# A change to a kernel

A Trainium2 kernel in raw Bass. Each change is traced through the code before it is run; then its result is given, and at the end why.

## The inputs

From the reference program:

~~~python
kernel_name = 'mk_seq_postln_d2_jaxref_r8_4fcd9f'
~~~

The reference program's inputs, by name, type and shape:

~~~text
L0_attn_x: float32 [4, 512, 128]
L0_attn_W_qkv: float32 [384, 128]
L0_attn_W_out: float32 [128, 128]
L0_ffn_shared_w1: float32 [512, 128]
L0_ffn_shared_w2: float32 [128, 512]
L0_ffn_experts_w1: float32 [8, 512, 128]
L0_ffn_experts_w2: float32 [8, 128, 512]
L0_ffn_gate_w: float32 [8, 128]
L1_attn_norm_w: float32 [128]
L1_attn_W_in: float32 [128, 512]
L1_attn_conv_w: float32 [256, 1, 4]
L1_attn_W_x: float32 [256, 96]
L1_attn_W_dt: float32 [64, 256]
L1_attn_b_dt: float32 [256]
L1_attn_A_log: float32 [256, 16]
L1_attn_D_param: float32 [256]
L1_attn_W_out: float32 [256, 128]
L1_ffn_w_router: float32 [128, 8]
L1_ffn_w_gate: float32 [8, 128, 512]
L1_ffn_w_up: float32 [8, 128, 512]
L1_ffn_w_down: float32 [8, 512, 128]
L1_ffn_ws_gate: float32 [128, 512]
L1_ffn_ws_up: float32 [128, 512]
L1_ffn_ws_down: float32 [512, 128]
~~~

## The kernel

This version passes the check below. Parts that the changes do not touch are left out, as marked.

~~~python
import numpy as np
import concourse.bass as bass
from concourse import mybir
from contextlib import ExitStack, contextmanager
F32 = mybir.dt.float32
BF16 = mybir.dt.bfloat16
I32 = mybir.dt.int32
U32 = mybir.dt.uint32
ALU = mybir.AluOpType
ACT = mybir.ActivationFunctionType
AXX = mybir.AxisListType.X
ds = bass.ds
P = 128
D = 128
NB = 4
S = 512
QT = S // P
T = NB * S
NT = T // P
NE = 8
HID = 512
HB = HID // P
ROUTED = (2 * T + NE * (P - 1)) // P
SLOTS = NT + ROUTED
ROWS = ROUTED * P
CLEAR = 3
XW = D + 2
BACK = 4 * T
# ... lines 29 to 34 left out
LN_EPS = 1e-5
RMS_EPS = 1e-6
SCALE = float(D) ** -0.5
NEVER = -3.0e38
class Steps:
    def __init__(self, eng, sem):
        self.eng, self.sem, self.n, self.marks = eng, sem, 0, 0
    def mark(self, ins):
        ins.then_inc(self.sem, 1)
        self.n = self.n + 1
        self.marks += 1
    def link(self, ins):
        self.mark(ins)
        self.eng.wait_ge(self.sem, self.n)
    @contextmanager
    def loop(self, lo, hi, per):
        base, before = self.n, self.marks
        with self.eng.Fori(0, hi - lo) as i:
# ... lines 53 to 58 left out
        self.sem, self.base = sem, base
    def at(self, n):
        return self.sem, n + self.base
def build(nc, a, out):
    ctx = ExitStack()
    with ctx:
# ... lines 65 to 69 left out
        xn_rows = nc.dram_tensor("xn_rows", (T, D), F32).ap()
        y_shared = nc.dram_tensor("y_shared", (T, D), F32).ap()
        y_choice = nc.dram_tensor("y_choice", (2 * T, D), F32).ap()
# ... lines 73 to 75 left out
        before = sb("before", [P, P])
        wq = sb("wq", [P, D]); wk = sb("wk", [P, D]); wv = sb("wv", [P, D]); woT = sb("woT", [P, D])
        wqk = sb("wqk", [P, D]); wvo = sb("wvo", [P, D])
        gate = [sb(f"gate{l}", [P, NE]) for l in range(2)]
        w1 = sb("w1", [P, (NE + 1) * HID])
# ... lines 81 to 94 left out
        w_out = sb("w_out", [P, EH, D])
        diag = sb("diag", [P, EH * KC, P])
        sel = sb("sel", [3 * BC, BC * P], BF16)
        normed = sb("normed", [P, QT, D])
        normT = sb("normT", [P, S])
        pre = sb("pre", [P, QT, D])
# ... lines 101 to 104 left out
        half = sb("half", [P, NT])
        eps = sb("eps", [P, 2, NT])
        logits = sb("logits", [P, NT, NE])
        rank8 = sb("rank8", [P, NE]); rank8i = sb("rank8i", [P, NE], I32)
        slot_row = sb("slot_row", [P, ROUTED]); slot_rowi = sb("slot_rowi", [P, ROUTED], I32)
# ... lines 110 to 115 left out
        gates = [sb(f"gates{k}", [P, NT]) for k in range(2)]
# ... lines 117 to 121 left out
        slot_ef = sb("slot_ef", [P, ROUTED])
        slot_m = sb("slot_m", [P, SLOTS])
        token = sb("token", [P, NT]); tokeni = sb("tokeni", [P, NT], I32)
        dest = sb("dest", [P, SLOTS], U32); choice = sb("choice", [P, SLOTS])
        slot_e = sb("slot_e", [P, SLOTS], I32)
        xin = [sb(f"xin{k}", [P, XW]) for k in range(4)]
        xT = [sb(f"xT{k}", [P, P]) for k in range(2)]
        wide = sb("wide", [P, 8 * HID])
        th, ga, hs, hT = ([wide[:, (2 * j + k) * HID:(2 * j + k + 1) * HID] for k in range(2)] for j in range(4))
        yout = [sb(f"yout{k}", [P, D]) for k in range(4)]
        work = sb("work", [P, 12 * 1024])
        def area(at, *shape):
            n = int(np.prod(shape))
            v = work[:, at:at + n]
            if len(shape) == 2:
                v = v.rearrange("p (a b) -> p a b", a=shape[0])
            return v
        past = area(11792, ROUTED, NE)
        xb = area(0, QT, D)
        xbT = area(512, S)
        qmT = area(1024, S)
        v_all = area(1536, T)
        probs = area(3584, QT, S)
# ... lines 145 to 153 stand in the diff
        u1 = area(4352, EH, S); u2 = area(5376, EH, S); u3 = area(6400, EH, S)
        delta = area(7424, EH, S); du = area(8448, EH, S)
        ssq = area(12032, NT); rms = area(12032 + NT, NT)
        res = area(9472, S)
        dA = [area(9984 + 1024 * k, EH, S) for k in range(2)]
        st, hc = ([wide[:, (2 * j + k) * EH * S:(2 * j + k + 1) * EH * S].rearrange("p (h t) -> p h t", h=EH)
                   for k in range(2)] for j in range(2))
        def halves_in(w, at):
            return w[:, at:at + EH * S].rearrange("p (h t) -> p h t", h=EH)
        dbu = [halves_in(w1, k * EH * S) for k in range(2)]
        yg = halves_in(w1, 2 * EH * S); one_w = halves_in(w1, 3 * EH * S)
        cc = [w2[:, k * S:(k + 1) * S] for k in range(2)]
        dts = w2[0:DTR, 2 * S:3 * S]
        hc += [halves_in(w2, (4 + k * EH) * S) for k in range(2)]
        d_diag = [wq, wk]
        hi = sb("hi", [3 * BC, S], BF16); mid = sb("mid", [3 * BC, S], BF16)
        parts = sb("parts", [3 * BC, S], BF16)
        ps = ctx.enter_context(nc.psum_tensor("ps", [P, 8, 512], F32))
        def bank(k, n=512):
            return ps[:, k, 0:n]
        def tile_of(ap, t):
            return ap[:, ds(t * D, D)]
        def x_tile(t):
            return x_all[:, ds(t * XW, D)]
        def x_seq(b):
            return x_all[:, ds(b * QT * XW, QT * XW)].rearrange("p (q w) -> p q w", w=XW)[:, :, 0:D]
        def tiles(ap):
            return ap.rearrange("p (q d) -> p q d", d=D)
        def layers(name, per_layer):
            s = sem(name)
            return [Share(s, l * per_layer) for l in range(2)]
# ... lines 185 to 187 left out
        zero_set = sem("zero_set"); xs_zeroed = sem("xs_zeroed")
        consts = sem("consts"); diag_set = sem("diag_set")
        w_ps = sem("w_ps"); w_set = sem("w_set")
        pool_step = sem("pool_step"); dve_step = sem("dve_step"); act_step = sem("act_step")
# ... lines 192 to 195 left out
        stats_set = layers("stats_set", NB); rstd_set = layers("rstd_set", NB)
        normed_set = layers("normed_set", NB); kept = layers("kept", NB)
        xs_stored = layers("xs_stored", 16 * NB)
        nT_ps = layers("nT_ps", NB); nT_set = layers("nT_set", NB)
        logit_ps = layers("logit_ps", NB); logits_set = layers("logits_set", NB)
        mask_set = layers("mask_set", 1); count_ps = layers("count_ps", 1)
        counts_taken = layers("counts_taken", 1)
        gap_set = layers("gap_set", 1); egap_set = layers("egap_set", 1)
        rows_set = layers("rows_set", 2); scattered = layers("scattered", 16 * 2 * NT)
        xin_loaded_ = [layers(f"xin_loaded{k}", 16 * fills(k)) for k in range(4)]
        xin_loaded = [[r[l] for r in xin_loaded_] for l in range(2)]
        x_ps = layers("x_ps", SLOTS); xT_set = layers("xT_set", SLOTS)
        h_ps = layers("h_ps", SLOTS); th_set = layers("th_set", SLOTS)
        hs_set = layers("hs_set", SLOTS); hT_ps = layers("hT_ps", SLOTS)
        hT_set = layers("hT_set", SLOTS); y_ps = layers("y_ps", SLOTS)
        yout_set = layers("yout_set", SLOTS)
        ys_stored_ = [layers(f"ys_stored{k}", 16 * NT // 4) for k in range(4)]
        ys_sent_ = [layers(f"ys_sent{k}", 16 * (fills(k) - NT // 4)) for k in range(4)]
        ys_sent = [[r[l] for r in ys_sent_] for l in range(2)]
        ys_stored = [[r[l] for r in ys_stored_] for l in range(2)]
# ... lines 216 to 223 stand in the diff
        conv_ps = sem("conv_ps"); conv_th = sem("conv_th"); z_th = sem("z_th"); xa_set = sem("xa_set")
        zs_set = sem("zs_set"); dtl_ps = sem("dtl_ps"); bc_ps = sem("bc_ps"); dts_set = sem("dts_set"); hi_set = sem("hi_set")
        parts_set = sem("parts_set"); dl_ps = sem("dl_ps"); soft_abs = sem("soft_abs"); soft_exp = sem("soft_exp")
        soft_ln = sem("soft_ln"); soft_fix = sem("soft_fix"); du_set = sem("du_set"); delta_set = sem("delta_set")
        b_ps = sem("b_ps"); c_ps = sem("c_ps"); dA_set = sem("dA_set"); cc_set = sem("cc_set")
        dbu_set = sem("dbu_set"); st_set = sem("st_set"); hc_set = sem("hc_set"); y_sum = sem("y_sum")
        yg_set = sem("yg_set"); o_ps = sem("o_ps"); o_added = sem("o_added")
        block = ctx.enter_context(nc.Block())
        LOOP_LO = NT + 4 + 1
        LOOP_TRIPS = (SLOTS - 2 - LOOP_LO) // 4
        COUNT_STEP, EGAP_STEP = -1, 1
        def slot_steps(loop, step):
            for i in range(-2, LOOP_LO):
                step(0, i)
            with loop as m:
                for k in range(4):
                    step(m, LOOP_LO + k)
# ... lines 241 to 246 stand in the diff
        def wait_pos(eng, s, value):
            if isinstance(value, int) and value <= 0:
                return
            eng.wait_ge(*s.at(value))
        @block.sync
        def _(sp):
            def load_seq(b):
                if not isinstance(b, int):
                    sp.wait_ge(xbT_ps, b)
                sp.dma_start(xb, a["x"][ds(b * S, S), :].rearrange("(q p) d -> p q d", p=P)).then_inc(xb_loaded, 16)
            def load_weights(done, *pairs):
                for dst, name in pairs:
                    sp.dma_start(dst[:], a[name]).then_inc(done, 16)
            load_seq(0)
            load_weights(ld_att, (wq, "wq"), (wk, "wk"), (wv, "wv"), (woT, "woT"))
            load_weights(ld_gate, (gate[0], "gate0"), (gate[1], "gate1"))
            sp.dma_start(x_all[:].rearrange("p (t w) -> p t w", w=XW)[:, :, 0:D],
                         a["x"].rearrange("(t p) d -> p t d", p=P)).then_inc(ld_x, 16)
            with sp.Fori(1, NB) as b:
                load_seq(b)
            load_weights(ld_ss, (norm_w, "norm_w"), (w_in, "w_in"), (conv, "conv"), (w_dtl, "w_dtl"), (w_bc3, "w_bc3"),
                         (w_dt, "w_dt"), (b_dt, "b_dt"), (a_log, "a_log"), (d_par, "d_par"), (w_out, "w_out"))
            def moe(l):
                def keep_rows(b):
                    sp.wait_ge(*normed_set[l].at(b + 1))
                    sp.dma_start(xn_rows[ds(b * S, S), :].rearrange("(q p) d -> p q d", p=P),
# ... lines 273 to 277 left out
                def load_own(i, k):
                    load(i, k, xn_rows[ds(i * P, P), :], D)
                def load_routed(i, k):
                    load(i, k, xs[l][ds((i - NT) * P, P), :], XW)
                with sp.Fori(0, NB - 1) as b:
# ... lines 283 to 288 left out
                with sp.Fori(0, (NT - 4) // 4) as m:
# ... lines 290 to 292 left out
                trips = ROUTED // 4
                with sp.Fori(0, trips) as m:
# ... lines 295 to 301 left out
                for b in range(NB):
                    if b >= 2:
                        sp.wait_ge(*gathered[l][b % 2].at(b // 2 * 48))
                    for dst, src in ((shared, y_shared[b * S:(b + 1) * S, :]), (y_k[0], y_choice[b * S:(b + 1) * S, :]),
                                     (y_k[1], y_choice[T + b * S:T + (b + 1) * S, :])):
                        sp.dma_start(tiles(dst[:, b * S:(b + 1) * S]), src.rearrange("(q p) d -> p q d", p=P))\
                            .then_inc(gathered[l][b % 2].sem, 16)
# ... lines 309 to 311 left out
            with sp.Fori(0, NB) as b:
                sp.wait_ge(*layer_out[1].at(b + 1))
                sp.dma_start(out[ds(b * S, S), :].rearrange("(q p) d -> p q d", p=P),
                             x_seq(b)).then_inc(out_stored, 16)
            sp.wait_ge(out_stored, 16 * NB)
        @block.tensor
        def _(pe):
# ... lines 319 to 346 left out
            def attend(b, first, final):
# ... lines 348 to 353 left out
                def turn(q):
                    pe.wait_ge(probs_set, b * QT + (q + 1))
                    if q > 0 or not first:
# ... lines 357 to 360 left out
                def context(q):
                    pe.wait_ge(pT_set, b * QT + (q + 1))
                    if q == 0 and not first:
                        pe.wait_ge(ctx_added, b)
                    for k in range(QT):
                        last = mm_(ps[:, 4, q * P:(q + 1) * P], pT[q % 2][:, k * P:(k + 1) * P],
                                   tile_of(v_all, b * QT + k), start=(k == 0), stop=(k == QT - 1))
# ... lines 368 to 373 left out
                if not first:
# ... lines 375 to 378 left out
            with pe.Fori(1, NB - 1) as b:
# ... lines 380 to 382 left out
            def moe(l):
                wa, wb, wc = ((w1, None, w2), (wg, wu, wd))[l]
# ... lines 385 to 394 left out
                def expert_of(i, k):
# ... lines 396 to 400 left out
                    if k not in expert:
                        expert[k] = pe.value_load(slot_e[0:1, ds(i, 1)], min_val=0, max_val=NE * HID)
                    return expert[k]
                def step(m, k):
# ... lines 405 to 410 left out
                    if valid(x):
# ... lines 412 to 414 left out
                        tr(bank(0, P), xin[q][:, 0:D], ident[:, :]).then_inc(x_ps[l].sem, 1)
                    if valid(h):
# ... lines 417 to 420 left out
                        last = mm_(bank(hbank[0] + p), xT[p][:, :], wa[:, ds(e, HID)], start=True, stop=True)
                        if wb is not None:
                            last = mm_(bank(hbank[1] + p), xT[p][:, :], wb[:, ds(e, HID)], start=True, stop=True)
# ... lines 424 to 433 left out
                    if valid(y):
# ... lines 435 to 438 left out
                        for j in range(HB):
                            last = mm_(bank(1, D), hT[p][:, j * P:(j + 1) * P], wc[:, ds(e + j * D, D)],
                                       start=(j == 0), stop=(j == HB - 1))
                        last.then_inc(y_ps[l].sem, 1)
                slot_steps(pe.Fori(0, LOOP_TRIPS), step)
# ... lines 444 to 457 left out
            def convolve(x, h, taps):
                if taps[0] == 0:
                    pe.wait_ge(xi_set, x * EH + (h + 1))
                for k in taps:
                    last = mm_(bank(5 - h), diag[:, h * KC + k, :], xi[:, h, k:k + S], start=(k == 0), stop=(k == KC - 1))
# ... lines 463 to 566 left out
            with pe.Fori(1, NB - 1) as b:
# ... lines 568 to 577 left out
        def _(act):
            A = nc.scalar.activation
            steps = Steps(act, act_step)
            def cp(dst, src, **kw):
                return A(dst, src, ACT.Copy, **kw)
# ... lines 583 to 589 left out
            def values(b):
                act.wait_ge(v_ps, b + 1)
                cp(v_all[:, ds(b * S, S)], bank(6)).then_inc(v_set, 1)
# ... lines 593 to 595 left out
            def attend(b, first, final):
                def soften(q):
                    act.wait_ge(nmax_set, b * QT + (q + 1))
                    A(probs[:, q, :], bank(q), ACT.Exp, bias=nmx[:, q:q + 1], scale=SCALE,
                      accum_out=rs[:, q:q + 1]).then_inc(probs_set, 1)
# ... lines 601 to 610 left out
                if not first:
# ... lines 612 to 615 left out
            act.dma_start(w1[:], a["w1"]).then_inc(ld_f0, 16)
            with act.Fori(1, NB - 1) as b:
# ... lines 618 to 621 left out
            def moe(l):
                def exp_gaps():
                    act.wait_ge(*gap_set[l].at(1))
                    A(egap[:, :], gap[:, :], ACT.Exp).then_inc(egap_set[l].sem, 1)
                    if l:
                        act.wait_ge(*gap_set[l].at(2))
                        A(sc[:, :, :], l2[:, :, :], ACT.Exp).then_inc(egap_set[l].sem, 1)
                def step(m, k):
# ... lines 630 to 632 left out
                        exp_gaps()
                    if valid(h):
                        p = (k + 1) % 2
                        act.wait_ge(*h_ps[l].at(h + 1))
                        wait_pos(act, hs_set[l], h - 1)
                        A(th[p], bank(4 + p), ACT.Tanh, scale=0.5).then_inc(th_set[l].sem, 1)
                    if valid(t):
                        p = k % 2
                        act.wait_ge(*hT_ps[l].at(t + 1))
                        wait_pos(act, y_ps[l], t - 1)
                        cp(hT[p], bank(2 + p)).then_inc(hT_set[l].sem, 1)
                    if valid(y):
                        q = (k - 1) % 4
                        act.wait_ge(*y_ps[l].at(y + 1))
                        if isinstance(y, int) and y < NT + 4:
                            wait_pos(act, ys_stored[l][q], y // 4 * 16)
                        else:
                            wait_pos(act, ys_sent[l][q], (m + ((k - 1) // 4 - NT // 4)) * 16)
                        A(yout[q][:, :], bank(1, D), ACT.Copy, scale=0.5).then_inc(yout_set[l].sem, 1)
                        if isinstance(y, int) and y < NT:
# ... lines 653 to 667 stand in the diff
            def scale_rows(x):
                for q in range(QT):
                    last = A(xn[:, q, :], x_tile(x * QT + q), ACT.Copy, scale=rms[:, ds(x * QT + q, 1)])
                last.then_inc(xn_set, 1)
            def take_xnT(x):
                act.wait_ge(xn_ps, x + 1)
                A(xnT, bank(5), ACT.Copy, scale=norm_w[:, 0:1]).then_inc(xnT_set, 1)
            def take_xi(x):
                for h in range(EH):
                    act.wait_ge(xi_ps, x * EH + (h + 1))
                    cp(xi[:, h, KC - 1:KC - 1 + S], bank(5 - h)).then_inc(xi_set, 1)
            def tanh_conv(x, h):
                act.wait_ge(conv_ps, x * EH + (h + 1))
                A(u1[:, h, :], bank(5 - h), ACT.Tanh).then_inc(conv_th, 1)
            def take_dt_low(x):
                act.wait_ge(dtl_ps, x + 1)
                cp(dts, ps[0:DTR, 5, :]).then_inc(dts_set, 1)
            def soft_parts(x):
                act.wait_ge(dl_ps, x + 1)
                act.wait_ge(xa_set, x * EH + EH)
                for h in range(EH):
                    steps.mark(A(u1[:, h, :], bank(4 + h), ACT.Abs, bias=b_dt[:, h:h + 1]))
                for h in range(EH):
                    last = A(u3[:, h, :], bank(4 + h), ACT.Relu, bias=b_dt[:, h:h + 1])
                last.then_inc(soft_abs, 1)
                act.wait_ge(act_step, steps.n)
                A(u2, u1, ACT.Exp, scale=-1.0).then_inc(soft_exp, 1)
# ... lines 695 to 697 left out
            def soft_log(x):
                act.wait_ge(soft_exp, x + 1)
                A(u1, u2, ACT.Ln, bias=1.0).then_inc(soft_ln, 1)
            def tanh_z(b):
                for h in range(EH):
                    act.wait_ge(z_ps, b * EH + (h + 1))
                    A(u2[:, h, :], bank(3 + h), ACT.Tanh, scale=0.5).then_inc(z_th, 1)
            def keep(b):
                act.wait_ge(*normed_set[1].at(b + 1))
                cp(x_seq(b), normed[:, :, :]).then_inc(kept[1].sem, 1)
            def decay(n, j):
                if not isinstance(n, int) or n >= 2:
                    act.wait_ge(st_set, n - 1)
                for h in range(EH):
                    lo = 1 if h else 0
                    last = A(dA[j % 2][:, h, lo:S], delta[:, h, lo:S], ACT.Exp, scale=a_neg[:, j + h * NS:j + h * NS + 1])
# ... lines 714 to 719 left out
            def states(b, after, before):
                act.wait_ge(delta_set, b + 1)
                decay(b * NS, 0)
                for j in range(NS):
# ... lines 724 to 729 left out
                        tanh_z(b)
                    if after:
                        if j == 7:
                            keep(b - 1)
                        if j == 8:
                            router(1, b - 1, 3)
                    if before:
                        if j == 1:
                            take_xnT(b + 1)
                        if j == 3:
                            take_xi(b + 1)
                        if j == 5:
                            tanh_conv(b + 1, 0)
                        if j == 7:
                            tanh_conv(b + 1, 1)
                        if j == 9:
                            take_dt_low(b + 1)
                        if j == 10:
                            soft_parts(b + 1)
                        if j == 12:
# ... lines 750 to 765 stand in the diff
            states(NB - 1, True, False)
            router(1, NB - 1, 3)
            keep(NB - 1)
            moe(1)
        @block.vector
        def _(dve):
            V = nc.vector
            steps = Steps(dve, dve_step)
            link = steps.link
            def take_qm(b):
                dve.wait_ge(qm_ps, b + 1)
                V.tensor_copy(qmT, bank(5)).then_inc(qmT_set, 1)
            def take_logits(l, b, k=6):
                dve.wait_ge(*logit_ps[l].at(b + 1))
                V.tensor_copy(logits[:].rearrange("p t e -> p (t e)")[:, ds(b * QT * NE, QT * NE)],
                              ps[:, k, 0:QT * NE]).then_inc(logits_set[l].sem, 1)
            def norm_stats(done):
                for q in range(QT):
                    steps.mark(V.bn_stats(stats[:, q, :], pre[:, q, :]))
                dve.wait_ge(dve_step, steps.n)
                V.tensor_copy(stats_n[:, :], stats[:, :, 0])
                for q in range(QT - 1):
                    V.bn_aggr(mv[:, q, :], stats[:, q, :])
                done(V.bn_aggr(mv[:, QT - 1, :], stats[:, QT - 1, :]))
            NORM_STEPS = QT
            def norm_apply(l, b):
                dve.wait_ge(*rstd_set[l].at(b + 1))
                for q in range(QT):
                    last = V.tensor_scalar(normed[:, q, :], pre[:, q, :], mv[:, q, 0:1], rstd[:, q:q + 1],
                                           ALU.subtract, ALU.mult)
# ... lines 796 to 799 left out
            def attend_norm(b):
                dve.wait_ge(ctx_ps, b * QT + QT)
                for q in range(QT):
                    last = V.scalar_tensor_tensor(out=pre[:, q, :], in0=ps[:, 4, q * P:(q + 1) * P],
                                                  scalar=rinv[:, q:q + 1], in1=x_tile(b * QT + q),
                                                  op0=ALU.mult, op1=ALU.add)
# ... lines 806 to 810 left out
            def attend(b, first, final):
                for q in range(QT):
                    dve.wait_ge(scores_ps, b * QT + (q + 1))
                    link(V.reduce_max(mx[:, q:q + 1], bank(q), AXX))
                    V.tensor_scalar(nmx[:, q:q + 1], mx[:, q:q + 1], -SCALE, None, ALU.mult).then_inc(nmax_set, 1)
                if not final:
                    take_qm(b + 1)
                if not first:
# ... lines 819 to 822 left out
                link(V.reciprocal(rinv, rs))
# ... lines 824 to 826 left out
            with steps.loop(1, NB - 1, QT + 1 + ATT_NORM) as b:
# ... lines 828 to 838 left out
            link(V.tensor_scalar(token[:, :], token[:, :], -1.0 / T, float(BACK // T), ALU.mult, ALU.add))
            x_words = x_all[:].rearrange("p (t w) -> p t w", w=XW)[:, :, D:XW]
            def moe(l):
# ... lines 842 to 846 left out
                def routing():
                    dve.wait_ge(*logits_set[l].at(NB))
                    src = logits
                    for k in range(2):
                        link(V.reduce_max(mm[k][:, :], src[:, :, :], AXX))
                        link(V.tensor_tensor(eq[:, :, :], src[:, :, :], over_e(mm[k][:, :]), ALU.is_equal))
                        link(V.tensor_tensor(sc[:, :, :], eq[:, :, :], over_t(rank8[:, :]), ALU.mult))
                        link(V.reduce_max(ms[k][:, :], sc[:, :, :], AXX))
                        link(V.tensor_tensor(oh[k][:, :, :], sc[:, :, :], over_e(ms[k][:, :]), ALU.is_equal))
                        if k == 0:
                            link(V.scalar_tensor_tensor(out=l2[:, :, :].rearrange("p t e -> p (t e)"),
                                                        in0=oh[0][:, :, :].rearrange("p t e -> p (t e)"), scalar=NEVER,
                                                        in1=logits[:, :, :].rearrange("p t e -> p (t e)"),
                                                        op0=ALU.mult, op1=ALU.add))
                            src = l2
                        yield
                    V.tensor_tensor(mask[:, :, :], oh[0][:, :, :], oh[1][:, :, :], ALU.add).then_inc(mask_set[l].sem, 1)
# ... lines 864 to 874 left out
                    link(V.tensor_tensor_scan(incl[:, :, :].rearrange(flat), carry[:, :, :].rearrange(flat),
                                              tot[:, :, :].rearrange(flat), 0.0, ALU.mult, ALU.add))
                    link(V.tensor_scalar(cnt_i[:, :], incl[:, :, NT - 1], float(P - 1), None, ALU.add))
                    link(V.tensor_scalar(cnt_i[:, :], cnt_i[:, :], 7, None, ALU.arith_shift_right))
                    yield
                    link(V.tensor_scalar(cnt[:, :], cnt_i[:, :], float(P), None, ALU.mult))
                    link(V.tensor_tensor_scan(ends[:, :], ones[:, 0:NE], cnt[:, :], 0.0, ALU.mult, ALU.add))
                    link(V.tensor_tensor(offs[:, :], ends[:, :], cnt[:, :], ALU.subtract))
                    link(V.tensor_tensor(incl[:, :, :], incl[:, :, :], tot[:, :, :], ALU.subtract))
                    link(V.tensor_tensor(pos[:, :, :], incl[:, :, :].rearrange("p e t -> p t e"),
                                         pos[:, :, :], ALU.add))
                    yield
                    link(V.tensor_tensor(pos[:, :, :], pos[:, :, :], over_t(offs[:, :]), ALU.add))
                    V.tensor_copy(x_words[:, :, 0], token[:, :])
                    V.tensor_copy(x_words[:, :, 1], ms[0][:, :])
                    for k in range(2):
                        link(V.tensor_tensor(posk[:, :, :], pos[:, :, :], oh[k][:, :, :], ALU.mult))
# ... lines 892 to 897 left out
                    shp = [P, ROUTED, NE]
# ... lines 899 to 901 left out
                    V.tensor_scalar(slot_m[:, NT:SLOTS], slot_ef[:, :], -1.0, float(NE), ALU.mult, ALU.add)
                    V.tensor_scalar(slot_e[:, NT:SLOTS], slot_ef[:, :], float(NE - 1), float(HID),
                                    ALU.min, ALU.mult).then_inc(rows_set[l].sem, 1)
                    yield
                    dve.wait_ge(*egap_set[l].at(1))
                    if l:
                        dve.wait_ge(*egap_set[l].at(2))
                        link(V.reduce_sum(zsum[:, :], sc[:, :, :], AXX))
                        link(V.tensor_scalar(zsum[:, :], zsum[:, :], 1e-8, 1.0, ALU.mult, ALU.add))
                        link(V.tensor_tensor(den[:, :], zsum[:, :], egap[:, :], ALU.add))
                    else:
                        link(V.tensor_scalar(den[:, :], egap[:, :], 1.0, None, ALU.add))
                    link(V.reciprocal(gates[0][:, :], den[:, :]))
                    link(V.tensor_tensor(gates[1][:, :], gates[0][:, :], egap[:, :], ALU.mult))
                    yield
                route = routing()
                def step(m, k):
# ... lines 919 to 923 left out
                    if valid(x) and (not isinstance(x, int) or x >= NT):
                        q = (k + 2) % 4
                        dve.wait_ge(*xin_loaded[l][q].at((m + (k + 2) // 4 + 1) * 16))
                        link(V.scalar_tensor_tensor(out=choice[:, ds(x, 1)], in0=xin[q][:, D + 1:XW],
                                                    scalar=slot_m[:, ds(x, 1)], in1=xin[q][:, D:D + 1],
                                                    op0=ALU.is_equal, op1=ALU.add))
                        V.tensor_scalar(dest[:, ds(x, 1)], choice[:, ds(x, 1)], -float(T), float(BACK + T),
                                        ALU.mult, ALU.add)
                    if valid(x):
                        p = k % 2
                        dve.wait_ge(*x_ps[l].at(x + 1))
                        wait_pos(dve, h_ps[l], x - 1)
                        V.tensor_copy(xT[p][:, :], bank(0, P)).then_inc(xT_set[l].sem, 1)
                    if valid(h):
                        p = (k + 1) % 2
                        dve.wait_ge(*th_set[l].at(h + 1))
                        wait_pos(dve, hT_ps[l], h - 1)
                        if l:
                            link(V.scalar_tensor_tensor(out=ga[p], in0=th[p], scalar=1.0, in1=bank(4 + p),
                                                        op0=ALU.add, op1=ALU.mult))
                            V.tensor_tensor(hs[p], ga[p], bank(6 + p), ALU.mult).then_inc(hs_set[l].sem, 1)
                        else:
# ... lines 946 to 980 stand in the diff
            link(V.memset(dA[0][:, 1, 0:1], 0.0))
            V.memset(dA[1][:, 1, 0:1], 0.0).then_inc(a_set, 1)
            def activate(x, h):
                dve.wait_ge(conv_th, x * EH + (h + 1))
                V.scalar_tensor_tensor(out=xa[:, h, :], in0=u1[:, h, :], scalar=1.0, in1=bank(5 - h),
                                       op0=ALU.add, op1=ALU.mult).then_inc(xa_set, 1)
            def one_plus(x):
                dve.wait_ge(soft_exp, x + 1)
                V.tensor_scalar(one_w, u2, 1.0, -1.0, ALU.add, ALU.add).then_inc(fix_mid, 1)
            def split_bc(x):
                dve.wait_ge(hi_set, x + 1)
                link(V.tensor_tensor(res[0:3 * BC, :], ps[0:3 * BC, 3, :], hi[:, :], ALU.subtract))
                link(V.tensor_copy(mid[:, :], res[0:3 * BC, :]))
            def soft_sum(x):
                dve.wait_ge(soft_ln, x + 1)
                link(V.tensor_tensor(u3, u3, u1, ALU.add))
            def hand_over(x):
                if not isinstance(x, int) or x > 0:
                    dve.wait_ge(c_ps, x * NS)
                V.tensor_copy(parts[0:BC, :], hi[0:BC, :])
                V.tensor_copy(parts[BC:2 * BC, :], mid[BC:2 * BC, :])
# ... lines 1002 to 1006 left out
                V.tensor_tensor(delta, u3, u2, ALU.add).then_inc(delta_set, 1)
            def weigh_input(x):
                dve.wait_ge(delta_set, x + 1)
                link(V.tensor_tensor(du, delta, xa, ALU.mult))
            def activate_z(b):
                if not isinstance(b, int) or b > 0:
                    dve.wait_ge(yg_set, b)
                for h in range(EH):
                    dve.wait_ge(z_th, b * EH + (h + 1))
                    V.scalar_tensor_tensor(out=zs[:, h, :], in0=u2[:, h, :], scalar=1.0, in1=bank(3 + h),
                                           op0=ALU.add, op1=ALU.mult).then_inc(zs_set, 1)
            def gate_sum(b):
                dve.wait_ge(y_sum, b * NS + NS)
                dve.wait_ge(zs_set, b * EH + EH)
                V.scalar_tensor_tensor(out=yg, in0=ps[:, 6:8, :], scalar=0.5, in1=zs,
                                       op0=ALU.mult, op1=ALU.mult).then_inc(yg_set, 1)
            def add_residual(b):
                dve.wait_ge(o_ps, b + 1)
                V.scalar_tensor_tensor(out=pre[:, :, :], in0=x_seq(b), scalar=2.0,
                                       in1=tiles(bank(3)), op0=ALU.mult, op1=ALU.add).then_inc(o_added, 1)
                dve.wait_ge(o_added, b + 1)
                norm_stats(lambda ins: ins.then_inc(stats_set[1].sem, 1))
            def state(n, j, between):
# ... lines 1030 to 1032 left out
                V.tensor_tensor(dbu[j % 2], du, bank(j % 2).unsqueeze(1).to_broadcast([P, EH, S]), ALU.mult)\
# ... lines 1034 to 1039 left out
                V.tensor_tensor_scan(st[j % 2].rearrange("p h t -> p (h t)"),
                                     dA[j % 2].rearrange("p h t -> p (h t)"),
                                     dbu[j % 2].rearrange("p h t -> p (h t)"), 0.0,
                                     ALU.mult, ALU.add).then_inc(st_set, 1)
            def states(b, after, before):
                for j in range(NS):
# ... lines 1046 to 1050 left out
                                add_residual(b - 1)
                            if j == 6:
                                if not isinstance(b, int) or b > 1:
                                    reuse(1, b - 2)
                                norm_apply(1, b - 1)
                            if j == 10:
                                take_logits(1, b - 1, 3)
                        if j == 2:
                            activate_z(b)
                        if before:
                            if j in (7, 9):
                                activate(b + 1, (j - 7) // 2)
                            if j == 12:
                                one_plus(b + 1)
                            if j == 13:
                                split_bc(b + 1)
                            if j == 14:
                                soft_sum(b + 1)
                            if j == 15:
                                hand_over(b + 1)
# ... lines 1071 to 1078 stand in the diff
            hand_over(0)
            weigh_input(0)
            states(0, False, True)
            states(1, True, True)
            with steps.loop(2, NB - 1, NORM_STEPS + 4) as b:
                states(b, True, True)
            states(NB - 1, True, False)
            gate_sum(NB - 1)
            add_residual(NB - 1)
            reuse(1, NB - 2)
            norm_apply(1, NB - 1)
            take_logits(1, NB - 1, 3)
            moe(1)
        @block.gpsimd
        def _(pool):
            G = nc.gpsimd
            steps = Steps(pool, pool_step)
            link = steps.link
            link(G.memset(ident[:, :], 0.0))
            G.affine_select(out=ident[:, :], in_=ident[:, :], compare_op=ALU.not_equal, fill=1.0, base=0,
                            pattern=[[-1, P]], channel_multiplier=1).then_inc(consts, 1)
            G.memset(ones[:, :], 1.0).then_inc(consts, 1)
            pool.wait_ge(consts, 2)
            G.affine_select(out=before[:, :], in_=ones[:, :], compare_op=ALU.is_gt, fill=0.0, base=0,
                            pattern=[[1, P]], channel_multiplier=-1).then_inc(consts, 1)
            link(G.memset(half[:, :], -0.5))
            link(G.memset(eps[:, 0, :], LN_EPS))
            G.memset(eps[:, 1, :], RMS_EPS).then_inc(consts, 1)
            G.memset(zero, 0.0).then_inc(zero_set, 1)
            sel3 = sel[:].rearrange("r (j m) -> r j m", m=P)
            link(G.memset(sel[:], 0.0))
            for g in range(2):
                link(G.affine_select(out=sel3, in_=sel3, compare_op=ALU.not_equal, fill=1.0,
                                     base=-g * BC, pattern=[[-1, BC], [0, P]], channel_multiplier=1))
            G.affine_select(out=sel3, in_=sel3, compare_op=ALU.not_equal, fill=1.0,
                            base=-2 * BC, pattern=[[-1, BC], [0, P]], channel_multiplier=1).then_inc(consts, 1)
            G.iota(rank8i[:, :], pattern=[[-1, NE]], base=NE, channel_multiplier=0).then_inc(consts, 1)
            G.iota(tokeni[:, :], pattern=[[P, NT]], base=0, channel_multiplier=1).then_inc(consts, 1)
            G.iota(slot_rowi[:, :], pattern=[[P, ROUTED]], base=0, channel_multiplier=0).then_inc(consts, 1)
            def diagonals():
                pool.wait_ge(ld_ss, 160)
                link(G.tensor_scalar(conv[:, :, :], conv[:, :, :], 0.5, None, ALU.mult))
                for h in range(EH):
                    for k in range(KC):
                        G.tensor_scalar(diag[:, h * KC + k, :], ident[:, :], conv[:, h, k:k + 1], None, ALU.mult)\
                            .then_inc(diag_set, 1)
                    G.tensor_scalar(d_diag[h][:, :], ident[:, :], d_par[:, h:h + 1], None, ALU.mult)\
                        .then_inc(diag_set, 1)
            def inverse_std(l, b):
                pool.wait_ge(*stats_set[l].at(b + 1))
                link(G.tensor_tensor(mv[:, :, 1], mv[:, :, 1], eps[:, 0, 0:QT], ALU.add))
                G.tensor_tensor(rstd[:, :], mv[:, :, 1], half[:, 0:QT], ALU.pow).then_inc(rstd_set[l].sem, 1)
            def clear_rows(l, lo, hi):
                pool.dma_start(xs[l].rearrange("(p c) w -> p (c w)", p=P)[:, lo * XW:hi * XW],
                               zero[:, lo * XW:hi * XW]).then_inc(xs_zeroed, 16)
            def norm_attention():
                def one(b):
                    inverse_std(0, b)
                    pool.wait_ge(*normed_set[0].at(b + 1))
                    G.tensor_copy(x_seq(b), normed[:, :, :]).then_inc(kept[0].sem, 1)
                one(0)
                pool.wait_ge(zero_set, 1)
# ... lines 1141 to 1151 stand in the diff
                pool.wait_ge(soft_ln, x + 1)
                G.tensor_tensor(u2, u2, one_w, ALU.subtract).then_inc(soft_fix, 1)
            def states(b, after, before):
                for j in range(NS):
                    n = b * NS + j
                    pool.wait_ge(st_set, n + 1)
                    pool.wait_ge(cc_set, n + 1)
                    if not isinstance(n, int) or n >= 4:
                        pool.wait_ge(y_sum, n - 3)
                    G.tensor_tensor(hc[j % 4], st[j % 2],
                                    cc[j % 2].unsqueeze(1).to_broadcast([P, EH, S]), ALU.mult).then_inc(hc_set, 1)
                    if j == 4 and after:
                        inverse_std(1, b - 1)
# ... lines 1165 to 1172 stand in the diff
                states(NB - 1, True, False)
                inverse_std(1, NB - 1)
            def moe(l):
                pool.wait_ge(*rows_set[l].at(1))
                pool.wait_ge(*kept[l].at(NB))
                pool.wait_ge(xs_zeroed, 16 * (1 + l * ROUTED // CLEAR))
                for t in range(NT):
                    for k in range(2):
                        G.indirect_dma_start(out=xs[l], out_offset=bass.IndirectOffsetOnAxis(ap=rows[k][:, t:t + 1], axis=0),
                                             in_=x_all[:, t * XW:(t + 1) * XW], in_offset=None).then_inc(scattered[l].sem, 16)
                if l == 0:
                    diagonals()
                for y in range(NT, SLOTS):
                    if l == 0 and (y - NT) % CLEAR == 0:
                        clear_rows(1, y - NT, y - NT + CLEAR)
                    pool.wait_ge(*yout_set[l].at(y + 1))
                    G.indirect_dma_start(out=y_choice, out_offset=bass.IndirectOffsetOnAxis(ap=dest[:, y:y + 1], axis=0),
                                         in_=yout[y % 4][:, :], in_offset=None, bounds_check=2 * T - 1,
                                         oob_is_err=False).then_inc(ys_sent[l][y % 4].sem, 16)
            norm_attention()
# ... lines 1193 to 1195 left out
def kernel(**inputs):
# ... lines 1197 to 1199 left out
    put = {"x": a["L0_attn_x"].reshape(T, D)}
    qkv = a["L0_attn_W_qkv"].reshape(D, 3, D)
    put["wq"], put["wk"], put["wv"] = qkv[:, 0], qkv[:, 1], qkv[:, 2]
    put["woT"] = a["L0_attn_W_out"].T
    up = lambda w, shared: np.concatenate([w, shared[None]]).transpose(1, 0, 2).reshape(D, -1)
    down = lambda w, shared: (np.concatenate([w, shared[None]]).reshape(NE + 1, HB, P, D)
                              .transpose(2, 0, 1, 3).reshape(P, -1))
    put["gate0"] = a["L0_ffn_gate_w"].T
    put["w1"] = up(a["L0_ffn_experts_w1"].transpose(0, 2, 1), a["L0_ffn_shared_w1"].T)
    put["w2"] = down(a["L0_ffn_experts_w2"].transpose(0, 2, 1), a["L0_ffn_shared_w2"].T)
# ... lines 1210 to 1229 left out
    out = nc.dram_tensor("out", (T, D), F32, kind="ExternalOutput").ap()
    build(nc, args, out)
    r = run_bass_kernel_spmd(nc, [{f"in_{k}": v for k, v in put.items()}], core_ids=[0])
    return r.results[0]["out"].reshape(NB, S, D)
~~~

## The check

Each version is built for the chip and then run in the instruction-level simulator with its race detector on. The run must end, and the outputs must be finite and agree with the reference within bounds. A version can fail by a data race, a semaphore race, a deadlock, NaN or inf, wrong values, a read of memory that it has not written, or a refusal by the build. The simulator fills memory that was never written with NaN and refuses most reads of bytes that still belong to an earlier tile.

## Change 1, to the kernel above

~~~diff
--- before.py
+++ after.py
@@ -145,9 +145,10 @@
         pT = [area(5632 + 512 * k, S) for k in range(2)]
         mx = area(6656, QT); nmx = area(6660, QT); rs = area(6664, QT); rinv = area(6668, QT)
         zero = area(6720, ROUTED * XW)
-        shared = area(0, T)
-        y_k = [area(2048 + 2048 * k, T) for k in range(2)]
-        all_stats = area(6144, NT, 6); all_mv = area(6240, NT, 2); srt = area(6272, NT); inv = area(6288, NT)
+        shared = wide[:, 0:T]
+        y_k = [w1[:, k * T:(k + 1) * T] for k in range(2)]
+        all_stats, all_mv, srt, inv = (wide[:, T + at:T + at + NT * n] for at, n in ((0, 6), (96, 2), (128, 1), (144, 1)))
+        all_stats = all_stats.rearrange("p (t s) -> p t s", s=6); all_mv = all_mv.rearrange("p (t s) -> p t s", s=2)
         xn = area(0, QT, D); xnT = area(512, S)
         xi = area(1024, EH, S + KC - 1)
         xa = area(2304, EH, S); zs = area(3328, EH, S)
@@ -216,8 +217,8 @@
         gathered_ = [layers(f"gathered{k}", NB // 2 * 48) for k in range(2)]
         gathered = [[r[l] for r in gathered_] for l in range(2)]
         rms_mid = sem("rms_mid"); fix_mid = sem("fix_mid")
-        var_set = layers("var_set", 1)
-        std_set = layers("std_set", 1); layer_out = layers("layer_out", NB)
+        var_set = layers("var_set", 2)
+        std_set = layers("std_set", 2); layer_out = layers("layer_out", NB)
         out_stored = sem("out_stored")
         a_set = sem("a_set"); ssq_set = sem("ssq_set"); rms_set = sem("rms_set"); xn_set = sem("xn_set")
         xn_ps = sem("xn_ps"); xnT_set = sem("xnT_set"); xi_ps = sem("xi_ps"); z_ps = sem("z_ps"); xi_set = sem("xi_set")
@@ -241,6 +242,7 @@
             for i in range(LOOP_LO + 4 * LOOP_TRIPS, SLOTS + 1):
                 step(0, i)
         before_ps, tiles_ps = (ps[:, 0, P + k * NT * NE:P + (k + 1) * NT * NE] for k in range(2))
+        GROUPS = (((0, 1), (1, NB)), ((0, NB // 2), (NB // 2, NB)))
         def valid(i, n=SLOTS):
             return not isinstance(i, int) or 0 <= i < n
         ROUTE_STEPS = 9
@@ -653,15 +655,19 @@
                             act.wait_ge(*yout_set[l].at(y + 1))
                             act.dma_start(y_shared[y * P:(y + 1) * P, :], yout[q][:, :]).then_inc(ys_stored[l][q].sem, 16)
                 slot_steps(act.Fori(0, LOOP_TRIPS), step)
-                act.wait_ge(*var_set[l].at(1))
-                A(srt, all_mv[:, :, 1], ACT.Sqrt).then_inc(std_set[l].sem, 1)
-                if l == 0:
-                    with act.Fori(0, NB) as b:
-                        act.wait_ge(*layer_out[0].at(b + 1))
-                        for q in range(QT):
-                            last = A(tile_of(y_k[1], b * QT + q), x_tile(b * QT + q), ACT.Square, scale=D ** -0.5,
-                                     accum_out=ssq[:, ds(b * QT + q, 1)])
-                        last.then_inc(ssq_set, 1)
+                if l:
+                    for g in range(2):
+                        deviate(l, g)
+            def deviate(l, g):
+                first, end = GROUPS[l][g]
+                act.wait_ge(*var_set[l].at(g + 1))
+                A(srt[:, first * QT:end * QT], all_mv[:, first * QT:end * QT, 1], ACT.Sqrt).then_inc(std_set[l].sem, 1)
+            def squares(b):
+                act.wait_ge(*layer_out[0].at(b + 1))
+                for q in range(QT):
+                    last = A(tile_of(shared, b * QT + q), x_tile(b * QT + q), ACT.Square, scale=D ** -0.5,
+                             accum_out=ssq[:, b * QT + q:b * QT + q + 1])
+                last.then_inc(ssq_set, 1)
             moe(0)
             act.wait_ge(ld_ss, 160)
             A(a_neg[:, :], a_log[:, :], ACT.Exp).then_inc(a_set, 1)
@@ -750,16 +756,22 @@
                             take_hi(b + 1)
                         if j == 12:
                             soft_log(b + 1)
+            deviate(0, 0)
+            squares(0)
             act.wait_ge(rms_set, 1)
             scale_rows(0)
             take_xnT(0)
             take_xi(0)
+            deviate(0, 1)
             for h in range(EH):
                 tanh_conv(0, h)
             take_dt_low(0)
             soft_parts(0)
             soft_log(0)
             take_hi(0)
+            for b in range(1, NB):
+                squares(b)
+            act.wait_ge(rms_set, 2)
             states(0, False, True)
             with steps.loop(1, NB - 1, EH) as b:
                 states(b, True, True)
@@ -946,35 +958,47 @@
                             V.scalar_tensor_tensor(out=hs[p], in0=th[p], scalar=1.0, in1=bank(4 + p),
                                                    op0=ALU.add, op1=ALU.mult).then_inc(hs_set[l].sem, 1)
                 slot_steps(steps.loop(0, LOOP_TRIPS, 4 * l + 4), step)
-                for b in range(NB):
-                    own = [tile_of(shared, b * QT + q) for q in range(QT)]
-                    dve.wait_ge(*gathered[l][b % 2].at((b // 2 + 1) * 48))
-                    link(V.tensor_tensor(tiles(shared[:, b * S:(b + 1) * S]), x_seq(b),
-                                         tiles(shared[:, b * S:(b + 1) * S]), ALU.add))
-                    for k in range(2):
-                        for q in range(QT):
-                            t = b * QT + q
-                            steps.mark(V.scalar_tensor_tensor(out=own[q], in0=tile_of(y_k[k], t),
-                                                              scalar=gates[k][:, t:t + 1], in1=own[q],
-                                                              op0=ALU.mult, op1=ALU.add))
-                        dve.wait_ge(dve_step, steps.n)
+                if l:
+                    for b in range(NB):
+                        combine(l, b)
+                        if b == NB // 2 - 1:
+                            variances(l, 0)
+                        if b == NB // 2:
+                            norm_group(l, 0)
+                    variances(l, 1)
+                    norm_group(l, 1)
+            def combine(l, b):
+                own = [tile_of(shared, b * QT + q) for q in range(QT)]
+                dve.wait_ge(*gathered[l][b % 2].at((b // 2 + 1) * 48))
+                link(V.tensor_tensor(tiles(shared[:, b * S:(b + 1) * S]), x_seq(b),
+                                     tiles(shared[:, b * S:(b + 1) * S]), ALU.add))
+                for k in range(2):
                     for q in range(QT):
-                        steps.mark(V.bn_stats(all_stats[:, b * QT + q, :], own[q]))
+                        t = b * QT + q
+                        steps.mark(V.scalar_tensor_tensor(out=own[q], in0=tile_of(y_k[k], t), scalar=gates[k][:, t:t + 1],
+                                                          in1=own[q], op0=ALU.mult, op1=ALU.add))
                     dve.wait_ge(dve_step, steps.n)
-                    for t in range(b * QT, b * QT + QT):
-                        steps.mark(V.bn_aggr(all_mv[:, t, :], all_stats[:, t, :]))
+                for q in range(QT):
+                    steps.mark(V.bn_stats(all_stats[:, b * QT + q, :], own[q]))
                 dve.wait_ge(dve_step, steps.n)
-                V.tensor_scalar(all_mv[:, :, 1], all_mv[:, :, 1], LN_EPS, None, ALU.add).then_inc(var_set[l].sem, 1)
-                dve.wait_ge(*std_set[l].at(1))
-                link(V.reciprocal(inv, srt))
-                for b in range(NB):
+                for t in range(b * QT, b * QT + QT):
+                    steps.mark(V.bn_aggr(all_mv[:, t, :], all_stats[:, t, :]))
+            def variances(l, g):
+                first, end = GROUPS[l][g]
+                dve.wait_ge(dve_step, steps.n)
+                v = all_mv[:, first * QT:end * QT, 1]
+                V.tensor_scalar(v, v, LN_EPS, None, ALU.add).then_inc(var_set[l].sem, 1)
+            def norm_group(l, g):
+                first, end = GROUPS[l][g]
+                dve.wait_ge(*std_set[l].at(g + 1))
+                link(V.reciprocal(inv[:, first * QT:end * QT], srt[:, first * QT:end * QT]))
+                for b in range(first, end):
                     for t in range(b * QT, b * QT + QT):
                         last = V.tensor_scalar(x_tile(t), tile_of(shared, t), all_mv[:, t, 0:1], inv[:, t:t + 1],
                                                ALU.subtract, ALU.mult)
                     last.then_inc(layer_out[l].sem, 1)
             moe(0)
             reuse(0, NB - 1)
-            dve.wait_ge(*layer_out[0].at(NB))
             dve.wait_ge(a_set, 1)
             link(V.tensor_scalar(a_neg[:, :], a_neg[:, :], -1.0, None, ALU.mult))
             link(V.memset(xi[:, :, 0:KC - 1], 0.0))
@@ -1071,8 +1095,15 @@
                     state(b * NS + j, j, between)
                 if before:
                     weigh_input(b + 1)
+            combine(0, 0)
+            variances(0, 0)
+            norm_group(0, 0)
+            for b in range(1, NB):
+                combine(0, b)
+            variances(0, 1)
             for h in range(EH):
                 activate(0, h)
+            norm_group(0, 1)
             one_plus(0)
             split_bc(0)
             soft_sum(0)
@@ -1141,11 +1172,13 @@
                 clear_rows(0, 0, ROUTED)
                 with steps.loop(1, NB, 1) as b:
                     one(b)
-            def inverse_rms():
-                pool.wait_ge(ssq_set, NB)
-                G.tensor_tensor(ssq, ssq, eps[:, 1, :], ALU.add).then_inc(rms_mid, 1)
-                pool.wait_ge(rms_mid, 1)
-                G.tensor_tensor(rms, ssq, half[:, :], ALU.pow).then_inc(rms_set, 1)
+            def inverse_rms(g):
+                first, end = GROUPS[0][g]
+                own = slice(first * QT, end * QT)
+                pool.wait_ge(ssq_set, end)
+                G.tensor_tensor(ssq[:, own], ssq[:, own], eps[:, 1, own], ALU.add).then_inc(rms_mid, 1)
+                pool.wait_ge(rms_mid, g + 1)
+                G.tensor_tensor(rms[:, own], ssq[:, own], half[:, own], ALU.pow).then_inc(rms_set, 1)
             def lost_part(x):
                 pool.wait_ge(soft_exp, x + 1)
                 pool.wait_ge(fix_mid, x + 1)
@@ -1165,8 +1198,9 @@
                     if j == 13 and before:
                         lost_part(b + 1)
             def state_space():
-                inverse_rms()
+                inverse_rms(0)
                 lost_part(0)
+                inverse_rms(1)
                 states(0, False, True)
                 with steps.loop(1, NB - 1, 1) as b:
                     states(b, True, True)
~~~

### Trace

1. The diff, hunk by hunk.
 - Areas: `shared` moves from work 0:2048 to wide 0:2048. `y_k` moves from work to w1 0:2048 and 2048:4096. `all_stats`, `all_mv`, `srt` and `inv` move to wide 2048:2208.
 - Semaphores: `var_set` and `std_set` count 2 per layer. `GROUPS` is new.
 - Scalar: `deviate`, `squares` (output now in `shared`), and a second `rms_set` wait.
 - Vector: `combine`, `variances` and `norm_group` are split. The layer 0 calls move after the a_neg, xi and dA set-up, and the wait on `layer_out[0].at(NB)` goes away.
 - GpSimd: `inverse_rms(g)`, with `lost_part(0)` between the two calls.

2. Does the gather into wide and w1 hit live MoE data? wide holds th 0:1024, ga 1024:2048, hs 2048:3072 and hT 3072:4096. The gather also reads `y_choice`, whose rows come from arbitrary routed slots, so it needs all `ys_sent`. Its waits (lines 295 to 301) are left out, but the gather is unchanged. A sent slot implies `yout_set`, then `y_ps`, then the hT read, the hs transpose and the w1 matmul. Under that chain wide and w1 are idle. The sizes fit: 4096 of w1's 4608 columns, and 2208 of wide's 4096.

3. The statistics: 16*6=96, then mv 96:128, srt 128:144, inv 144:160. There is no overlap. DVE writes `all_stats`, `all_mv` and `inv` only after `dve.wait_ge(*gathered[l][b % 2]...)`, and ACT writes `srt` after `var_set`, so hs is finished.

4. Group counts. Layer 0 groups are b=0 and b=1..3; layer 1 groups are b=0..1 and b=2..3. `var_set[l].at(g + 1)` is 1 and 2 in layer 0, and 3 and 4 in absolute value in layer 1. Two increments per layer match. `layer_out` still gets 4 per layer. `variances` waits on `steps.n` after the `bn_aggr` marks. `norm_group` waits on std, then links the reciprocal before `inv` is read.

5. Is there a cycle in the layer 0 prologue? DVE: combine 0, variances 0, `std_set` 1, norm 0 gives `layer_out` 1. ACT: `squares(0)` gives `ssq_set` 1. Pool: `inverse_rms(0)` gives `rms_set` 1. ACT then scales and takes xnT and xi, and `deviate(0, 1)` waits for var 2. DVE reaches var 2 after combine 1..3 with no ACT dependence. ACT then runs `tanh_conv`; DVE `activate` follows and meets it, then norm 1 waits for std 2, already issued. ACT `soft_parts` needs `xa_set` 2, given before norm 1. `squares(1..3)` need `layer_out` 2..4, given by norm 1. Pool `lost_part(0)` needs `fix_mid` 1 (DVE after norm 1) and `soft_ln` 1 (ACT before squares 1). `inverse_rms(1)` needs `ssq_set` 4 and gives `rms_set` 2. No cycle in the printed lines.

6. `squares(b)` writes `shared` after norm has read tile b. st 0:2048 of wide is written later by the DVE scan. ACT's `rms_set` 2 wait needs all squares and precedes `decay`, whose product the scan uses. hc[0] at wide 2048 overlaps the statistics, but Pool writes it after `st_set`, which is after the DVE reads. `one_w` at w1 3072:4096 overlaps `y_k[1]`; DVE writes it after all combines. All closed.

7. `rms_mid` reaches 1 and 2, matching `g + 1`. The ssq columns are 0:4 and 4:16, so squares 1..3 never touch the first group.

8. The removed wait `dve.wait_ge(*layer_out[0].at(NB))`, with the combine ahead of it: what did it cover? Next come the a_neg scale, `V.memset(xi[:, :, 0:KC - 1], 0.0)`, and `memset(dA[0][:, 1, 0:1])` and `memset(dA[1][:, 1, 0:1])`. These now run before any `gathered` wait. xi at 1024 covers only attention leftovers and no longer meets `shared`. dA lies elsewhere.

9. dA[k] begins at 9984+1024k, so the memsets write columns 9984+512=10496 and 11008+512=11520. `zero` is area(6720, ROUTED*XW). ROUTED=(4096+1016)//128=39 and XW=130, so it spans 6720:11790. Both columns are inside `zero`. Who still reads `zero`? Pool in moe(0): `clear_rows(1, y - NT, y - NT + CLEAR)`, a DMA from `zero[:, lo*XW:hi*XW]`. The last trip has y=52, lo=36, hi=39: work 6720+4680=11400 to 11790. It contains 11520. The one with lo=27 (y=43) reads 10230:10620 and contains 10496.

10. Does anything order the y=52 clear before the memset? DVE waits for `a_set` 1, given by ACT after its moe(0), so after the last yout, slot 54. For slot 54, ACT waits on `ys_sent[2]` at (13-4)*16=144, nine sends: slots 18, 22, ..., 50. Slot 53 waits for slot 49's send. Slot 50's send is issued before the clear of y=52. Pool may still be behind `pool.wait_ge(*yout_set[l].at(52))` for y=51 while ACT finishes slots 52 to 54, because nothing on ACT waits for send 51. So even the issue of that clear is unordered with the memset.

11. Other chains. DVE's own slot waits (`xin_loaded`, `x_ps`, `h_ps`, `th_set`, `hT_ps`) come from SP, PE and ACT, none after a late send. `xs_zeroed` is waited on by Pool in moe(1), far later. `reuse(0, NB - 1)` has its body left out; its other calls guard `normed`, so its name and place do not suggest the clear.

12. What held this before? DVE had passed `gathered` for all b, which needed slots 52 to 54 sent, on the same Pool queue and after the clear. The Trainium skill's DMA page says two DMAs through one queue are not ordered in their writes, but that, within one queue of one SDMA engine, a later descriptor's completion does guarantee earlier ones have finished reading. The clear only reads `zero`, so that cover was plausible; it is gone now.

13. Values: the memset writes 0.0 over 0.0, so no wrong number results. It is still a write against an unfinished DMA read. Later users of the zero range (u3, delta, du, res, dA) follow `gathered` through combine 0 and stay covered.

14. Weighing. Counts, moved buffers and the prologue close. The fault met first is DVE's `memset(dA[1][:, 1, 0:1], 0.0)` at work column 11520 against the Pool DMA of `zero` 11400:11790. It is an ordering fault, possible rather than certain in timing, and an ordering-based detector should report it. The remaining doubt is the left-out body of `reuse` and whether the detector needs the two to overlap in time. The forecast is a data race.

Verdict before the run: it fails with a data race (chance of passing: 40 in 100).

### Result

The version failed with a data race.

~~~text
RaceCondition: Single-core race (core 0)
WRITE(work) without proper synchronization with prior op READ(work) that updates xs_zeroed to 224, but this WRITE only waited on xs_zeroed >= 208. The prior op is SDMA packets on SWDGE queue 0 (qPoolDynamic) engines 0,1,2,3,4,5,6,7,8,9,10,11,12,13,14,15 (#81 on engine 0).
Prior Instruction I-6853 :  PL DMACopy out=[dt.float32@xs1_set+4680:[[5070, 128], [1, 390]]] in=[dt.float32@work_set+11400:[[12288, 128], [1, 390]]] queue=qPoolDynamic mode=Copy oob_is_err=True cce_op=AluOpType.bypass single_packet=False ant_dge_precooked=False  update:S[xs_zeroed]+=16
Current Instruction I-5198 : DVE Memset wait:S[dve_step]>=116 out=[dt.float32@work_set+11520:[[12288, 128], [1, 1]]] mode=Const constant=0  update:S[a_set]++1
~~~

## Trying a fix

Steps 9, 10 and 14 found it: I-5198 writes column 11520 while I-6853, the fourteenth clear (224 = 14*16), reads from 11400; only 208 was waited for. The memsets need the `gathered` wait inside `combine(0, 0)`; moving both also covers column 10496.

~~~diff
--- before.py
+++ after.py
@@ -1003,6 +1003,4 @@
             link(V.tensor_scalar(a_neg[:, :], a_neg[:, :], -1.0, None, ALU.mult))
             link(V.memset(xi[:, :, 0:KC - 1], 0.0))
-            link(V.memset(dA[0][:, 1, 0:1], 0.0))
-            V.memset(dA[1][:, 1, 0:1], 0.0).then_inc(a_set, 1)
             def activate(x, h):
                 dve.wait_ge(conv_th, x * EH + (h + 1))
@@ -1097,4 +1095,6 @@
                     weigh_input(b + 1)
             combine(0, 0)
+            link(V.memset(dA[0][:, 1, 0:1], 0.0))
+            V.memset(dA[1][:, 1, 0:1], 0.0).then_inc(a_set, 1)
             variances(0, 0)
             norm_group(0, 0)
~~~

The gather likely waits for every send, including those queued behind the last clear, so its completion orders the memsets after that read. `a_set` still reaches 2, and `steps.n` counts the link outside any loop. A left-out wait for `a_set` 2 is released later, but `combine(0, 0)` needs only the gather and earlier work, so no cycle should arise. The main risk is a second fault in the moved buffers, hidden so far. Chance of passing: 82 in 100.

The patched version passed the check.

The pass confirms that a wait ahead of both memsets removes the race, and that the moved `a_set` increment blocks nothing in the simulator; the patched version was not run on a chip. It supplies the missing order and changes no value. It gives up the memsets' place before the first gather. The order rests on left-out gather waits, as the forecast's "likely" says. Of "The memsets need the `gathered` wait", only the memset of `dA[1]` needed further order, from this wait or another: the y=43 clear is the eleventh, 176, already within 208, so column 10496 needed no further cover.

## Why change 1 failed

The rule comes from the message: a compute engine's write, here a DVE memset, needs synchronization with an earlier DMA read of the same bytes. Before the change, the layer 0 `gathered` waits stood ahead of the memsets; the change puts the memsets first. The removed `dve.wait_ge(*layer_out[0].at(NB))` counts only the vector engine's own increments, so by itself it did not cover the clear.

On a chip the order is equally absent, but the memset puts 0.0 over 0.0, so the DMA reads zero either way. By the code only the checker objects (not run on a chip).

The trace in hindsight. Steps 9 and 10 decided it, and they hold: the last clear against `dA[1]`, with ACT held only by the send of slot 50. The count of 208 fits step 10: slot 50's send, which ACT waits for, follows the y=49 clear, the thirteenth, on the Pool queue. The y=43 clear, which step 9 listed without deciding, lies below that count. The doubt over the left-out body of `reuse` is settled: it gives no cover for the last clear. Steps 2 and 12 rested on left-out waits before the gather, and the pass of the patched version supports them. No second fault showed, and the patched version supports the closed counts and prologue in the simulator.

To carry over. When set-up writes are moved ahead of a block of waits, list each DMA that may still read or write the aliased bytes and count how far the remaining waits reach on its semaphore, for a read also through the completion of a later DMA on the same rings, down to the last trip of the issuing loop.
